# A change to a kernel

A Trainium2 kernel in raw Bass. Each change is traced through the code before it is run; then its result is given, and at the end why.

## The inputs

From the reference program:

~~~python
kernel_name = 'mk_conv_seq_d4_conv_nhwc768_r2_ee526c'
~~~

The reference program's inputs, by name, type and shape:

~~~text
x: float32 [2, 64, 64, 384]
L0_conv_w1: float32 [2, 8, 48, 48]
L0_conv_b1: float32 [2, 8, 48]
L0_conv_w2: float32 [2, 8, 48, 48]
L0_conv_b2: float32 [2, 8, 48]
L1_conv_ln1_g: float32 [384]
L1_conv_ln1_b: float32 [384]
L1_conv_ln2_g: float32 [384]
L1_conv_ln2_b: float32 [384]
L1_conv_w1: float32 [2, 8, 48, 48]
L1_conv_b1: float32 [2, 8, 48]
L1_conv_w2: float32 [2, 8, 48, 48]
L1_conv_b2: float32 [2, 8, 48]
L1_conv_mlp_w1: float32 [384, 1536]
L1_conv_mlp_b1: float32 [1536]
L1_conv_mlp_w2: float32 [1536, 384]
L1_conv_mlp_b2: float32 [384]
L2_conv_w1r: float32 [48, 48]
L2_conv_w1i: float32 [48, 48]
L2_conv_b1: float32 [48, 2]
L2_conv_w2r: float32 [48, 48]
L2_conv_w2i: float32 [48, 48]
L2_conv_b2: float32 [48, 2]
L3_conv_w1: float32 [8, 48, 48, 2]
L3_conv_b1: float32 [8, 48, 2]
L3_conv_w2: float32 [8, 48, 48, 2]
L3_conv_b2: float32 [8, 48, 2]
~~~

## The kernel

This version passes the check below. Parts that the changes do not touch are left out, as marked.

~~~python
from contextlib import ExitStack
import concourse.bass as bass
from concourse import mybir
ALU = mybir.AluOpType
ACT = mybir.ActivationFunctionType
F32 = mybir.dt.float32
F32R = mybir.dt.float32r
P = 128
BATCH, SIDE, CHANNELS = 2, 64, 384
BLOCKS, BLOCK = 8, 48
PAIR = 2 * BLOCK
PAIRS = CHANNELS // PAIR
ROWPAIRS = SIDE * SIDE // P
CHUNK = 4
CHUNKS = ROWPAIRS // CHUNK
HALF = SIDE // 2
HIDDEN = 4 * CHANNELS
KC, HC = CHANNELS // P, HIDDEN // P
TOKENS = 4 * P
TILES = BATCH * SIDE * SIDE // TOKENS
LAG = 2
WPART = 2 * CHANNELS
WPARTS = KC * HIDDEN // WPART
LAMBDA = 0.01
ONE_ROW = PAIR
ONE_GELU = 8.0
# ... lines 27 to 60 stand in the diff
        self.chain = chain_base
        self.n = len(self.groups)
        self.split = kh == SIDE
        self.skip = 0
# ... lines 65 to 69 left out
def first_of(i):
    return isinstance(i, int) and i == 0
# ... lines 72 to 74 left out
def make_layers():
    layers, base = [], 0
    for index, (kh, fwd, inv, act, shrink, norm) in enumerate([
            (SIDE, 1.0, 1.0 / (SIDE * SIDE), ACT.Relu, True, False),
            (HALF, 1.0 / SIDE, 1.0 / SIDE, ACT.Gelu, False, True),
            (SIDE, 1.0 / SIDE, 1.0 / SIDE, ACT.Relu, True, False),
            (SIDE, 1.0 / SIDE, 1.0 / SIDE, ACT.Relu, True, False)]):
        layers.append(Layer(index, kh, fwd, inv, act, shrink, norm, base))
# ... lines 83 to 86 left out
def build(nc, x, consts, spectral, ln1, lncol_in, cols, w1, w2, b2, out):
    layers = make_layers()
    with ExitStack() as ctx:
        def sb(name, shape):
            return ctx.enter_context(nc.sbuf_tensor(name, shape, F32))
        def sbr(name, shape):
            return ctx.enter_context(nc.sbuf_tensor(name, shape, F32R))
        def sem(name):
            return ctx.enter_context(nc.semaphore(name))
        after = [nc.dram_tensor(f"after_{n}", (BATCH, SIDE * SIDE, CHANNELS), F32).ap() for n in range(4)]
        layer_in = [x, after[0], after[2], after[3]]
        layer_out = [after[0], after[1], after[3], out]
        UNIT = ROWPAIRS * PAIR
        const = sb("const", [P, C_COLS])
# ... lines 101 to 103 left out
        colp = sb("colp", [P, HC + 2 * KC])
        stat = sb("stat", [P, 4, 6])
        mv = sb("mv", [P, BATCH * ROWPAIRS, 2])
        rstd = sb("rstd", [P, BATCH * ROWPAIRS])
        mv2 = sb("mv2", [P, 2, 4, 2])
        rstd2 = sb("rstd2", [P, 2, 4])
        power = sb("power", [P, 1])
# ... lines 111 to 116 stand in the diff
            def sb(name, shape, dtype=F32):
                return scope.enter_context(nc.sbuf_tensor(name, shape, dtype))
            with nc.sbuf_tensor("wraw", [P, WPART], F32) as wraw, \
                    nc.sbuf_tensor("st", [P, BATCH * ROWPAIRS, PAIRS, 6], F32) as st:
                pass
            sb("early", [P, 2 * 4 * CHANNELS])
# ... lines 123 to 130 stand in the diff
            h = sb("h", [P, 2, 2, 2 * P])
            clamp = sb("clamp", [P, 4 * PAIR])
            u = sb("u", [P, 2, 2, 2 * PAIR])
            v = sb("v", [P, SIDE, 2, HALF])
            vth, vtl = sb("vth", [P, 2, CHUNK * PAIR], F32R), sb("vtl", [P, 2, CHUNK * PAIR], F32R)
            wstage = sb("wstage", [P, 2, W_COLS])
            w = sb("w", [P, 2, W_COLS])
            wh, wl = sb("wh", [P, 2, ROWS], F32R), sb("wl", [P, 2, ROWS], F32R)
            xs = (sb("xs0", [P, UNIT]), xs1)
        with ExitStack() as scope:
            def sb(name, shape, dtype=F32):
                return scope.enter_context(nc.sbuf_tensor(name, shape, dtype))
# ... lines 143 to 145 left out
            xh = sb("xh", [P, 2, 4, CHANNELS])
            om = sb("om", [P, 2, 4, CHANNELS])
            mt = sb("mt", [P, KC, TOKENS])
            mth, mtl = sb("mth", [P, 2, KC, TOKENS], F32R), sb("mtl", [P, 2, KC, TOKENS], F32R)
# ... lines 150 to 158 stand in the diff
        basis_high, basis_low = sem("basis_high"), sem("basis_low")
        x_loaded = [[sem(f"x_loaded{b}{part}") for part in range(PARTS)] for b in range(BATCH)]
        stored = [[sem(f"stored{b}{part}") for part in range(PARTS)] for b in range(BATCH)]
        w_loaded, w_ready = sem("w_loaded"), sem("w_ready")
        f1_done, t_done, f2_done, m1_done = sem("f1_done"), sem("t_done"), sem("f2_done"), sem("m1_done")
        m2_done, f5_done, tt_done, f6_done = sem("m2_done"), sem("f5_done"), sem("tt_done"), sem("f6_done")
        y_ready, z_ready, zf_ready, h_ready = sem("y_ready"), sem("z_ready"), sem("zf_ready"), sem("h_ready")
# ... lines 166 to 172 stand in the diff
        wpart_loaded, wpart_high, wpart_low = sem("wpart_loaded"), sem("wpart_high"), sem("wpart_low")
        m_loaded = [sem("m_loaded0"), sem("m_loaded1")]
        m_stored = [sem("m_stored0"), sem("m_stored1")]
        st2_done, mv2_ready, rs2_step, rstd2_ready = sem("st2_done"), sem("mv2_ready"), sem("rs2_step"), sem("rstd2_ready")
        xh_ready, skip_ready = sem("xh_ready"), sem("skip_ready")
        turned, mt_ready, mt_high, mt_low = sem("turned"), sem("mt_ready"), sem("mt_high"), sem("mt_low")
        mm1_done, g_ready, g_high, g_low = sem("mm1_done"), sem("g_ready"), sem("g_high"), sem("g_low")
        mm2_done, om_ready = sem("mm2_done"), sem("om_ready")
        def basis(col, width=P):
            return const[:, col:col + width]
# ... lines 183 to 185 left out
        ident = basis(C_ID)
# ... lines 187 to 197 left out
        def tile_view(a, n):
            return a.rearrange("b (n j p) c -> p (b n) j c", p=P, j=4)[:, bass.ds(n, 1)].rearrange("p o j c -> p (o j) c")
        block = ctx.enter_context(nc.Block())
        @block.sync
# ... lines 202 to 208 stand in the diff
                sp.dma_start(part_buffer(xs[b], part),
                             part_view(layer_in[L.index], b, i, part)).then_inc(x_loaded[b][part], 16)
            def spectral_layer(L, loaded, following):
                if not loaded:
                    for part in range(PARTS):
                        load_part(L, 0, 0, part)
                    sp.dma_start(const[:, C_D2:], consts[:, C_D2:]).then_inc(s_const, 16)
# ... lines 216 to 218 left out
                if L.index == 0:
                    split_loads(0)
                def body(i, last):
                    if not last or following:
                        sp.wait_ge(w_ready, W_STEPS * (PAIRS * L.index + 1) + i * W_STEPS)
                        load_weights(following if last else L, 0 if last else i + 1)
                    for b in range(BATCH):
                        if L.index == 1 and last and b == 1:
                            for part in range(PARTS):
                                sp.wait_ge(stored[0][part], 16 * PAIRS * (L.index + 1))
                            for r in range(2):
                                sp.dma_start(xm[:, r], tile_view(after[1], r)).then_inc(m_loaded[r], 16)
                        for part in range(PARTS):
                            sp.wait_ge(res_ready, CHUNKS * (L.units + b) + PART_CHUNKS * (part + 1) + i * (2 * CHUNKS))
# ... lines 233 to 236 left out
                            elif following:
                                sp.wait_ge(stored[b][part], 16 * (PAIRS * L.index + 1))
# ... lines 239 to 242 left out
            def split_loads(matrix):
                for m in range(WPARTS):
                    if matrix or m:
                        sp.wait_ge(wpart_low, matrix * WPARTS + m)
                    if matrix == 0:
                        src = w1[m // 2 * P:(m // 2 + 1) * P, m % 2 * WPART:(m % 2 + 1) * WPART]
                    else:
                        src = w2[2 * m * P:2 * (m + 1) * P, :].rearrange("(k p) n -> p k n", p=P)
                    dst = wraw[:, :] if matrix == 0 else wraw[:, :].rearrange("p (k n) -> p k n", k=2)
                    sp.dma_start(dst, src).then_inc(wpart_loaded, 16)
                if matrix:
                    sp.dma_start(lnrow[:, :, :], ln1.rearrange("a c -> (a c)").partition_broadcast(P)
                                 .rearrange("p (a c) -> p a c", a=2)).then_inc(s_wts, 16)
                    sp.dma_start(lncol[0:PAIR, :, :], lncol_in).then_inc(s_wts, 16)
                    sp.dma_start(colp[:, :], cols).then_inc(s_wts, 16)
            def token_mlp_moves():
                for part in range(PARTS):
                    sp.wait_ge(stored[1][part], 16 * PAIRS * 2)
                sp.dma_start(b2row[:, :], b2.partition_broadcast(P)).then_inc(s_wts, 16)
                def body(i, last):
                    for r in range(2):
                        if last and r == 1:
                            for n in range(2):
                                sp.wait_ge(m_stored[n], 16 * TILES // (2 * BATCH))
# ... lines 267 to 269 left out
                        sp.wait_ge(om_ready, 4 * (r + 1) + i * 8)
                        sp.dma_start(tile_view(after[2], 2 * i + r), om[:, r]).then_inc(m_stored[r], 16)
                        if not last:
                            sp.dma_start(xm[:, r], tile_view(after[1], 2 * i + (2 + r))).then_inc(m_loaded[r], 16)
                iterate(sp, TILES // 2, body)
                for r in range(2):
                    sp.wait_ge(m_stored[r], 16 * TILES // 2)
# ... lines 277 to 283 left out
            for b in range(BATCH):
                for part in range(PARTS):
                    sp.wait_ge(stored[b][part], 16 * PAIRS * 4)
        @block.tensor
        def _(pe):
            pe.wait_ge(s_first, 16)
            def f1(L, b, i, k):
                if L.norm:
                    pe.wait_ge(centred, CHUNKS * b + k + 1 + i * (2 * CHUNKS))
                    src = res[:, b]
                else:
                    if k % PART_CHUNKS == 0:
                        pe.wait_ge(x_loaded[b][k // PART_CHUNKS], 16 * (PAIRS * L.index + 1) + i * 16)
                    src = xs[b]
                if k >= 2:
                    pe.wait_ge(y_ready, CHUNKS * (L.units + b) + k - 1 + i * (2 * CHUNKS))
                for j in range(CHUNK):
                    r = CHUNK * k + j
                    mm = pe.matmul(ps[0:PAIR, F1_BANKS[k % 2], j * P:(j + 1) * P],
                                   src[:, r * PAIR:(r + 1) * PAIR], basis(C_D1), start=True, stop=True)
                mm.then_inc(f1_done, 1)
            def post(L, b, i, t, beside):
                base = CHUNKS * (L.units + b)
                if t == 0:
                    pe.wait_ge(v_ready, L.chain + (b + 1) * L.n + i * (2 * L.n))
                    if beside:
                        pe.wait_ge(y_ready, base + 2 * CHUNKS - 1 + i * (2 * CHUNKS))
                    elif L.norm:
                        pe.wait_ge(mt_ready, KC)
                def to_frequencies():
                    if t < CHUNKS:
                        for j in range(CHUNK):
                            r = 2 * (CHUNK * t + j)
                            mm = pe.transpose(ps[:, TT_BANKS[t], j * PAIR:(j + 1) * PAIR],
                                              v[0:PAIR, r:r + 2].rearrange("p a b c -> p (a b c)"),
                                              ident[0:PAIR, 0:PAIR])
                        mm.then_inc(tt_done, 1)
                def to_columns():
                    k = t - POST_SKEW
                    if k >= 0:
# ... lines 324 to 326 left out
                        for m, (d, data) in enumerate([(d6h, vth), (d6h, vtl), (d6l, vth)]):
                            mm = pe.matmul(ps[:, F6_BANKS[k % 2], 0:CHUNK * PAIR], d[:, :], data[:, k % 2, :],
                                           start=m == 0, stop=m == 2)
                        mm.then_inc(f6_done, 1)
                for part in (to_frequencies, to_columns) if t == POST_SKEW else (to_columns, to_frequencies):
                    part()
            def turn(r, i, k):
                if k == 0:
                    pe.wait_ge(xh_ready, 4 * (r + 1) + i * 8)
                if k >= 2:
                    pe.wait_ge(mt_ready, KC * r + k - 1 + i * (2 * KC))
                for j in range(4):
                    mm = pe.transpose(ps[:, TURN_BANKS[k % 2], j * P:(j + 1) * P],
                                      xh[:, r, j, k * P:(k + 1) * P], ident)
                mm.then_inc(turned, 1)
            def chain(L, b, i, before, after):
                done = L.chain + b * L.n
                step = 2 * L.n
                if before:
                    before_done = CHUNKS * (before[0].units + before[1] + 1)
# ... lines 347 to 353 stand in the diff
                            pe.wait_ge(res_ready, before_done + before[2] * (2 * CHUNKS))
                        if k >= 1:
                            pe.wait_ge(v_ready, done + k + i * step)
                        for half, pos, col, width, to, first, final in L.groups[k][4]:
                            mm = pe.matmul(ps[0:PAIR, F5_BANK, to:to + width],
# ... lines 359 to 365 stand in the diff
                            pe.wait_ge(res_ready, before_done - 1 + before[2] * (2 * CHUNKS))
                        npos = L.groups[k][2]
                        to = ps[:, M2_BANK, 0:npos * 2 * PAIR].rearrange("p (a q n c) -> p a q n c", a=2, q=npos, n=2)
                        for pos in range(npos):
                            for n in range(2):
                                mm = pe.matmul(to[:, :, pos, n], h[0:ROWS, k % 2, n, pos * P:(pos + 1) * P],
# ... lines 372 to 378 stand in the diff
                        else:
                            pe.wait_ge(zf_ready, done + k + 1 + i * step)
                        if k == 0 and b == 0:
                            pe.wait_ge(w_ready, W_STEPS * (PAIRS * L.index + 1) + i * W_STEPS)
                        width = L.groups[k][2] * P
                        for n in range(2):
# ... lines 385 to 413 stand in the diff
                            post(*before, p, True)
                    k = t
                    if k < L.n:
                        if k == 0:
                            if L.norm:
                                pe.wait_ge(shifted, b + 1 + i * 2)
                            else:
                                pe.wait_ge(y_ready, CHUNKS * (L.units + b + 1) + i * (2 * CHUNKS))
                        s0, slots = L.groups[k][0:2]
                        for j in range(slots):
                            mm = pe.transpose(ps[:, T_BANK, j * PAIR:(j + 1) * PAIR],
                                              y[0:PAIR, s0 + j].rearrange("p a b -> p (a b)"),
                                              ident[0:PAIR, 0:PAIR])
                        mm.then_inc(t_done, 1)
                    if before and t < len(POST_BESIDE):
                        for p in POST_BESIDE[t][1]:
                            post(*before, p, True)
# ... lines 431 to 438 stand in the diff
                        f1(L, 0, 0, k)
                    if L.index > 0:
                        pe.wait_ge(om_ready, 4 * TILES)
# ... lines 442 to 444 left out
                def body(i, last):
                    before = (previous, 1, PAIRS - 1) if first_of(i) else (L, 1, i - 1)
                    after = (L, 0, i + 1) if not last else (following, 0, 0)
                    chain(L, 0, i, before if before[0] else None, (L, 1, i))
                    chain(L, 1, i, (L, 0, i), after if after[0] else None)
# ... lines 450 to 453 left out
            def token_mlp():
                def first(r, i, n):
                    if n == 0:
                        pe.wait_ge(mt_low, KC * (r + 1) + i * (2 * KC))
                    if n >= 2:
                        pe.wait_ge(g_ready, HC * r + n - 1 + i * (2 * HC))
                    for k in range(KC):
                        at = slice(k * HIDDEN + n * P, k * HIDDEN + (n + 1) * P)
                        for m, (a, b) in enumerate([(w1h, mth), (w1h, mtl), (w1l, mth)]):
                            mm = pe.matmul(ps[:, MM1_BANKS[n % 2], :], a[:, at], b[:, r, k, :],
                                           start=k == 0 and m == 0, stop=k == KC - 1 and m == 2)
                    mm.then_inc(mm1_done, 1)
                def second(r, i, n):
# ... lines 467 to 469 left out
                    at = slice(n * CHANNELS, (n + 1) * CHANNELS)
                    for j in range(4):
                        part = slice(j * P, (j + 1) * P)
                        for m, (a, b) in enumerate([(gh, w2h), (gh, w2l), (gl, w2h)]):
                            mm = pe.matmul(ps[:, MM2_BANKS[j], 0:CHANNELS], a[:, n % 4, part], b[:, at],
                                           start=n == 0 and m == 0, stop=n == HC - 1 and m == 2)
                        if n == HC - 1:
                            mm.then_inc(mm2_done, 1)
                def tile(r, i, following):
                    for t in range(HC + LAG):
                        if t < HC:
                            first(r, i, t)
                        if 0 <= t - TURN_AT < KC and following:
                            turn(*following, t - TURN_AT)
# ... lines 484 to 496 left out
        def _(act):
            def f1(L, b, i, k):
                act.wait_ge(f1_done, CHUNKS * (L.units + b) + k + 1 + i * (2 * CHUNKS))
                r = 2 * CHUNK * k
# ... lines 501 to 507 stand in the diff
                act.activation(to, src, ACT.Identity, scale=gcol[0:PAIR, 0:1]).then_inc(y_ready, 1)
                if k == CHUNKS - 1:
                    act.wait_ge(y_ready, CHUNKS * (L.units + b + 1) + i * (2 * CHUNKS))
                    act.activation(y[0:PAIR, 0, 0, :], y[0:PAIR, 0, 0, :], ACT.Identity,
                                   bias=gcol[0:PAIR, 1:2]).then_inc(shifted, 1)
            def post(L, b, i, t):
                if t < CHUNKS:
# ... lines 515 to 517 left out
                    act.activation(vth[:, t % 2, :], ps[:, TT_BANKS[t], 0:CHUNK * PAIR],
                                   ACT.Copy).then_inc(vt_high, 1)
            def turn(r, i, k):
                act.wait_ge(turned, KC * r + k + 1 + i * (2 * KC))
                act.activation(mt[:, k, :], ps[:, TURN_BANKS[k % 2], :], ACT.Identity,
                               scale=colp[:, HC + k:HC + k + 1],
                               bias=colp[:, HC + KC + k:HC + KC + k + 1]).then_inc(mt_ready, 1)
            def chain(L, b, i, before, after):
                done = L.chain + b * L.n
                step = 2 * L.n
                if before:
# ... lines 529 to 542 stand in the diff
                        for n in range(2):
# ... lines 544 to 555 stand in the diff
                            post(*before, p)
                    k = t
                    if k < L.n:
                        act.wait_ge(t_done, done + k + 1 + i * step)
                        n = L.groups[k][1] * PAIR
                        act.activation(z[:, k % 2, 0:n], ps[:, T_BANK, 0:n], ACT.Copy).then_inc(z_ready, 1)
                    if before and t < len(POST_BESIDE):
                        for p in POST_BESIDE[t][1]:
                            post(*before, p)
# ... lines 565 to 574 stand in the diff
                        act.activation(wpart(w1h, w2h, n), wraw[:, :], ACT.Copy).then_inc(wpart_high, 1)
            def spectral_layer(L, previous, following):
                if not previous:
                    for k in range(CHUNKS):
                        f1(L, 0, 0, k)
                def body(i, last):
                    before = (previous, 1, PAIRS - 1) if first_of(i) else (L, 1, i - 1)
                    after = (L, 0, i + 1) if not last else (following, 0, 0)
                    chain(L, 0, i, before if before[0] else None, (L, 1, i))
                    chain(L, 1, i, (L, 0, i), after if after[0] else None)
# ... lines 585 to 588 left out
            def token_mlp():
                def first(r, i, n):
                    act.wait_ge(mm1_done, HC * r + n + 1 + i * (2 * HC))
                    wait_past(act, g_low, HC * r + n - 1 + i * (2 * HC))
                    act.activation(g[:, n % 2, :], ps[:, MM1_BANKS[n % 2], :], ACT.Gelu,
                                   bias=colp[:, n:n + 1]).then_inc(g_ready, 1)
                    act.wait_ge(g_ready, HC * r + n + 1 + i * (2 * HC))
                    act.activation(gh[:, n % 4, :], g[:, n % 2, :], ACT.Copy).then_inc(g_high, 1)
                def tile(r, i, following):
                    for t in range(HC):
                        first(r, i, t)
                        if 0 <= t - TURN_AT < KC and following:
                            turn(*following, t - TURN_AT)
# ... lines 602 to 606 left out
            spectral_layer(layers[0], None, layers[1])
            spectral_layer(layers[1], layers[0], None)
            token_mlp()
            spectral_layer(layers[2], None, layers[3])
# ... lines 611 to 616 stand in the diff
            dve.tensor_tensor(d6l[:, :], basis(C_D6), d6h[:, :], ALU.subtract).then_inc(basis_low, 1)
            def chain(L, b, i, before, last):
                done = L.chain + b * L.n
                step = 2 * L.n
                urgent = L.norm or last
                shrunk = done - L.skip
                if before:
# ... lines 624 to 630 stand in the diff
                        if L.shrink:
                            dve.tensor_scalar(clamp[:, 0:2 * n], ps[:, M2_BANK, 0:2 * n], LAMBDA, -LAMBDA,
                                              ALU.min, ALU.max).then_inc(clamped, 1)
                            dve.wait_ge(clamped, shrunk + k + 1 + i * step)
                        for half in range(2):
                            rows = slice(half * SIDE, (half + 1) * SIDE)
                            for ri in range(2):
                                at = slice(ri * n, (ri + 1) * n)
                                to = u[ri * SIDE:(ri + 1) * SIDE, k % 2, half, 0:n]
                                if L.shrink:
                                    ins = dve.tensor_tensor(to, ps[rows, M2_BANK, at], clamp[rows, at], ALU.subtract)
# ... lines 642 to 660 stand in the diff
                    if before and before[0].index == 0:
                        if urgent:
                            start = AGGREGATE_AT[L.index] - CHUNKS // 2 + 1
                            chunks = range(2 * (t - start), 2 * (t - start) + 2)
# ... lines 665 to 670 left out
            def beside(L, b, i, last, t):
                if L.index == 0 and first_of(i) and t in SPLIT_STEPS:
                    split(b * WPARTS + SPLIT_STEPS[t])
                if L.norm:
                    unit = (1, i) if b == 0 else None if last else (0, i + 1)
                else:
                    unit = (0, 0) if L.index == 0 and last and b == 1 else None
                if unit:
                    if first_of(unit[1]) and t == AGGREGATE_AT[L.index]:
                        aggregate(unit[0])
                    n = t - (L.n - 1)
                    if 0 <= n < CHUNKS // 2:
                        centre(*unit, 2 * n)
                        centre(*unit, 2 * n + 1)
# ... lines 685 to 691 stand in the diff
                dve.tensor_tensor(wpart(w1l, w2l, n), wraw[:, :], wpart(w1h, w2h, n),
                                  ALU.subtract).then_inc(wpart_low, 1)
            def aggregate(b):
                dve.wait_ge(st_done, (2 * PAIRS - 1 + b) * ROWPAIRS)
                for r in range(b * ROWPAIRS, (b + 1) * ROWPAIRS):
                    dve.bn_aggr(mv[:, r, :], st[:, r].rearrange("p a b -> p (a b)")).then_inc(mv_ready, 1)
            def centre(b, i, k):
# ... lines 699 to 702 left out
                if k == 0:
                    if first_of(i):
                        dve.wait_ge(mv_ready, (b + 1) * ROWPAIRS)
                        dve.wait_ge(rstd_ready, b + 1)
                for r in range(k * CHUNK, (k + 1) * CHUNK):
                    at, row = slice(r * PAIR, (r + 1) * PAIR), b * ROWPAIRS + r
                    ins = dve.tensor_scalar(res[:, b, at], xs[b][:, at], mv[:, row, 0:1], rstd[:, row:row + 1],
                                            ALU.subtract, ALU.mult)
                ins.then_inc(centred, 1)
            def post(L, b, i, t):
                base = CHUNKS * (L.units + b)
                k = t - POST_SKEW
                if k == 0:
                    if L.norm:
                        dve.wait_ge(sum_ready, b + 1 + i * 2)
                    else:
                        for part in range(PARTS):
                            dve.wait_ge(x_loaded[b][part], 16 * (PAIRS * L.index + 1) + i * 16)
                    if not L.norm and not (L.index == 0 and first_of(i)):
                        for part in range(PARTS):
                            dve.wait_ge(stored[b][part], 16 * PAIRS * L.index + i * 16)
                if k >= 0:
                    dve.wait_ge(f6_done, base + k + 1 + i * (2 * CHUNKS))
                    at = slice(k * CHUNK * PAIR, (k + 1) * CHUNK * PAIR)
                    dve.tensor_tensor(res[:, b, at], ps[:, F6_BANKS[k % 2], 0:CHUNK * PAIR], xs[b][:, at],
                                      ALU.add).then_inc(res_ready, 1)
                if t < CHUNKS:
                    dve.wait_ge(vt_high, base + t + 1 + i * (2 * CHUNKS))
                    dve.tensor_tensor(vtl[:, t % 2, :], ps[:, TT_BANKS[t], 0:CHUNK * PAIR], vth[:, t % 2, :],
                                      ALU.subtract).then_inc(vt_low, 1)
# ... lines 733 to 745 left out
            def normalise(r, i):
                dve.wait_ge(mv2_ready, 4 * (r + 1) + i * 8)
                dve.wait_ge(rstd2_ready, r + 1 + i * 2)
                for j in range(4):
                    dve.tensor_scalar(xh[:, r, j, :], xm[:, r, j, :], mv2[:, r, j, 0:1], rstd2[:, r, j:j + 1],
                                      ALU.subtract, ALU.mult).then_inc(xh_ready, 1)
            def split_input(r, i, k):
                dve.wait_ge(mt_ready, KC * r + k + 1 + i * (2 * KC))
                dve.tensor_copy(mth[:, r, k, :], mt[:, k, :]).then_inc(mt_high, 1)
                dve.wait_ge(mt_high, KC * r + k + 1 + i * (2 * KC))
                dve.tensor_tensor(mtl[:, r, k, :], mt[:, k, :], mth[:, r, k, :],
                                  ALU.subtract).then_inc(mt_low, 1)
# ... lines 758 to 768 left out
            def token_mlp():
                def split_hidden(r, i, n):
                    dve.wait_ge(g_high, HC * r + n + 1 + i * (2 * HC))
                    dve.tensor_tensor(gl[:, n % 4, :], g[:, n % 2, :], gh[:, n % 4, :],
                                      ALU.subtract).then_inc(g_low, 1)
# ... lines 774 to 783 left out
                def tile(r, i, following):
                    for t in range(HC):
                        split_hidden(r, i, t)
                        if following:
# ... lines 788 to 791 left out
                            if 0 <= t - TURN_AT < KC:
# ... lines 793 to 804 left out
        def _(pool):
            pool.memset(power[:, :], -0.5).then_inc(rs_step, 1)
            pool.memset(eps[:, :], LN_EPS).then_inc(rs_step, 1)
            pool.wait_ge(s_const, 16)
            def weights(L, i):
                pool.wait_ge(w_loaded, 16 * (PAIRS * L.index + 1) + i * 16)
# ... lines 811 to 836 stand in the diff
                pool.tensor_tensor(gcol[0:PAIR, :], lncol[0:PAIR, bass.ds(i, 1), :].rearrange("p o a -> p (o a)"),
                                   const[0:PAIR, C_SIGN + 3:C_SIGN + 5], ALU.mult).then_inc(gcol_ready, 1)
            def gain(b, i):
                rv = res[:, b, :].rearrange("p (r c) -> p r c", c=PAIR)
                gain = lnrow[:, 0:1, bass.ds(i * PAIR, PAIR)].to_broadcast([P, ROWPAIRS, PAIR])
                pool.wait_ge(f1_done, CHUNKS * (layers[1].units + b + 1) + i * (2 * CHUNKS))
                pool.tensor_tensor(rv, rv, gain, ALU.mult).then_inc(gained, 1)
            def residual(b, i):
                xv = xs[b][:, :].rearrange("p (r c) -> p r c", c=PAIR)
                rv = res[:, b, :].rearrange("p (r c) -> p r c", c=PAIR)
                shift = lnrow[:, 1:2, bass.ds(i * PAIR, PAIR)].to_broadcast([P, ROWPAIRS, PAIR])
# ... lines 848 to 851 left out
            def spectral_layer(L, previous, following):
                def body(i, last):
                    if L.norm:
                        gain(1, i)
                        residual(1, i)
                    if not last:
                        if L.norm:
# ... lines 859 to 876 left out
            def root(b):
                at = slice(b * ROWPAIRS, (b + 1) * ROWPAIRS)
                pool.wait_ge(mv_ready, (b + 1) * ROWPAIRS)
                pool.tensor_tensor(rstd[:, at], mv[:, at, 1], eps[:, :].to_broadcast([P, ROWPAIRS]), ALU.add).then_inc(rs_step, 1)
                pool.wait_ge(rs_step, 3 + b)
                pool.tensor_tensor(rstd[:, at], rstd[:, at], power[:, :].to_broadcast([P, ROWPAIRS]), ALU.pow).then_inc(rstd_ready, 1)
            def token_mlp():
                def root2(r, i):
                    pool.wait_ge(mv2_ready, 4 * (r + 1) + i * 8)
                    pool.tensor_tensor(rstd2[:, r, :], mv2[:, r, :, 1], eps[:, :].to_broadcast([P, 4]), ALU.add).then_inc(rs2_step, 1)
                    pool.wait_ge(rs2_step, r + 1 + i * 2)
                    pool.tensor_tensor(rstd2[:, r, :], rstd2[:, r, :], power[:, :].to_broadcast([P, 4]), ALU.pow).then_inc(rstd2_ready, 1)
# ... lines 889 to 900 left out
def host_constants():
    import numpy as np
    n, f = np.arange(SIDE), 2 * np.pi / SIDE
    half = np.arange(HALF)
    col = np.stack([np.cos(f * np.outer(n, half)), -np.sin(f * np.outer(n, half))], 1)
    col[:, 1, 0] = (-1.0) ** n
    d1 = np.kron(np.eye(2), col.reshape(SIDE, SIDE))
    inv = 2 * col.transpose(1, 2, 0)
    inv[:, 0] /= 2
    d6 = np.kron(np.eye(2), inv.reshape(SIDE, SIDE))
    c, s = np.cos(f * np.outer(n, n)), np.sin(f * np.outer(n, n))
    o = np.zeros((SIDE, SIDE))
    d2 = np.block([[c, -s], [s, c]])
    d2a, d2b = np.block([[c, -s], [o, o]]), np.block([[o, o], [c, -s]])
    d5 = np.block([[c, s], [-s, c]])
    d5a = np.block([[c, o], [-s, o]])
    def pair(first):
        m = np.zeros((2, 2, HALF, 2, 2 * SIDE))
# ... lines 919 to 937 stand in the diff
    t[:, ONE_ROW, BIAS] = one
    return t
def kernel(**inputs):
    import numpy as np
    import concourse.bacc as bacc
    from concourse.bass_utils import run_bass_kernel_spmd
    a = {k: np.asarray(t) for k, t in inputs.items()}
    def all_blocks(t):
        return np.broadcast_to(t, (BLOCKS,) + t.shape)
    spectral = np.stack([
# ... lines 948 to 955 left out
    arrays = {
        "x": a["x"].reshape(BATCH, SIDE * SIDE, CHANNELS),
# ... lines 958 to 974 left out
~~~

## The check

Each version is built for the chip and then run in the instruction-level simulator with its race detector on. The run must end, and the outputs must be finite and agree with the reference within bounds. A version can fail by a data race, a semaphore race, a deadlock, NaN or inf, wrong values, a read of memory that it has not written, or a refusal by the build. The simulator fills memory that was never written with NaN and refuses most reads of bytes that still belong to an earlier tile.

## Change 1, to the kernel above

~~~diff
--- before.py
+++ after.py
@@ -27,34 +27,35 @@
 LN_EPS = 1e-5
 (C_D1, C_ID, C_D2, C_D2A, C_D2B, C_D5, C_D6) = [P * n for n in range(7)]
 C_D5P, C_D5P0, C_SIGN = 7 * P, 9 * P, 11 * P
-C_COLS = C_SIGN + 5
+C_COLS = C_SIGN + 6
 ROWS = PAIR + 1
+MIX = SIDE + BLOCK
 SECOND, BIAS = ROWS, ROWS + PAIR
 W_COLS = BIAS + 1
 PARTS = 4
 PART_CHUNKS = CHUNKS // PARTS
 W_STEPS = 8
-STAGES = 6
+STAGES = 5
 POST_SKEW = 2
 POST_STEPS = CHUNKS + POST_SKEW
-POST_BESIDE = (((), (2,)), ((3,), (4, 5)), ((6,), (7,)), ((8, 9), ()))
-F1_BESIDE = ((0,), (1,), (2, 3), (4, 5, 6), (7,))
+POST_BESIDE = (((), (2, 3)), ((4,), (5, 6)), ((7,), (8, 9)))
+F1_BESIDE = ((0, 1), (2, 3), (4, 5, 6), (7,))
 class Layer:
     def __init__(self, index, kh, forward, inverse, act, shrink, norm, chain_base):
         self.index, self.kh = index, kh
         self.forward, self.inverse = forward, inverse
         self.act, self.shrink, self.norm = act, shrink, norm
         if kh == SIDE:
-            self.groups = [(0, 1, 1, [(0, SIDE, C_D2A, [0]), (SIDE, SIDE, C_D2B, [0])],
+            self.groups = [(0, 1, 1, [(0, C_D2A), (0, C_D2B)],
                             [(0, 0, C_D5, SIDE, 0, True, True), (1, 0, C_D5, SIDE, SIDE, True, True)])]
             for s in range(1, HALF, 4):
                 n = min(4, HALF - s)
-                self.groups.append((s, n, 2, [(0, SIDE, C_D2, [0, 2]), (SIDE, SIDE, C_D2, [1, min(3, n - 1)])],
+                self.groups.append((s, n, 2, [(j, C_D2) for j in range(n)],
                                     [(j % 2, j // 2, C_D5, P, j * P, True, True) for j in range(n)]))
         else:
             self.groups = []
             for s in range(0, HALF, 4):
-                rows = [(j * HALF, HALF, C_D2A if s + j == 0 else C_D2, [j]) for j in range(4)]
+                rows = [(j, C_D2A if s + j == 0 else C_D2) for j in range(4)]
                 items = [(j, 0, C_D5P0 if s + j == 0 else C_D5P, 2 * P, 2 * j * P, True, True) for j in range(2)]
                 self.groups.append((s, 4, 1, rows, items))
         self.units = index * 2 * PAIRS
@@ -111,6 +112,7 @@
         eps = sb("eps", [P, 1])
         counts = sb("counts", [P, 4])
         d6h, d6l = sbr("d6h", [P, P]), sbr("d6l", [P, P])
+        z = sb("z", [P, 2, 4 * PAIR + SIDE - BLOCK])
         w1h, w1l = sbr("w1h", [P, KC * HIDDEN]), sbr("w1l", [P, KC * HIDDEN])
         w2h, w2l = sbr("w2h", [P, KC * HIDDEN]), sbr("w2l", [P, KC * HIDDEN])
         with ExitStack() as scope:
@@ -123,8 +125,6 @@
             xs1 = sb("xs1", [P, UNIT])
             res = sb("res", [P, 2, UNIT])
             y = sb("y", [P, HALF, 2, SIDE])
-            z = sb("z", [P, 2, 4 * PAIR])
-            zs = sb("zs", [P, 2, 4 * PAIR])
             with nc.sbuf_tensor("zf", [P, 2, 2, 2 * P], F32) as zf:
                 pass
             zfh, zfl = sb("zfh", [P, 2, 2, 2 * P], F32R), sb("zfl", [P, 2, 2, 2 * P], F32R)
@@ -150,9 +150,9 @@
             gh = sb("gh", [P, 4, TOKENS], F32R)
             b2row = sb("b2row", [P, CHANNELS])
         ps = ctx.enter_context(nc.psum_tensor("ps", [P, 8, 512], F32))
-        T_BANK, F2_BANK, T2_BANK, M1_BANK, M2_BANK, F5_BANK = range(6)
+        T_BANK, F2_BANK, SPARE_BANK, M1_BANK, M2_BANK, F5_BANK = range(6)
         F1_BANKS = (6, 7)
-        TT_BANKS = (6, M1_BANK, 7, 6, M1_BANK, 7, 6, 7)
+        TT_BANKS = (6, SPARE_BANK, 7, 6, SPARE_BANK, 7, 6, 7)
         F6_BANKS = (M2_BANK, F5_BANK)
         TURN_BANKS, MM1_BANKS, MM2_BANKS = (6, 7), (4, 5), (0, 1, 2, 3)
         s_first, s_const, s_wts = sem("s_first"), sem("s_const"), sem("s_wts")
@@ -166,7 +166,7 @@
         zf_low = sem("zf_low")
         clamped, u_ready, v_ready = sem("clamped"), sem("u_ready"), sem("v_ready")
         vt_high, vt_low, res_ready = sem("vt_high"), sem("vt_low"), sem("res_ready")
-        t2_done, zs_ready = sem("t2_done"), sem("zs_ready")
+        z_padded = sem("z_padded")
         gcol_ready, shifted = sem("gcol_ready"), sem("shifted")
         centred, gained, ln_step, sum_ready = sem("centred"), sem("gained"), sem("ln_step"), sem("sum_ready")
         st_done, mv_ready, rs_step, rstd_ready = sem("st_done"), sem("mv_ready"), sem("rs_step"), sem("rstd_ready")
@@ -202,7 +202,7 @@
         def _(sp):
             sp.dma_start(const[:, 0:C_D2], consts[:, 0:C_D2]).then_inc(s_first, 16)
             def load_weights(L, i):
-                sp.dma_start(wstage[0:ROWS, :, :],
+                sp.dma_start(wstage[0:MIX, :, :],
                              spectral[L.index].rearrange("(g k) p n -> p g k n", k=2)[:, bass.ds(i, 1)]
                              .rearrange("p o k n -> p (o k) n")).then_inc(w_loaded, 16)
             def load_part(L, b, i, part):
@@ -347,7 +347,7 @@
                     for p in range(POST_SKEW):
                         post(*before, p, True)
                 for t in range(L.n + STAGES - 1):
-                    k = t - 5
+                    k = t - 4
                     if 0 <= k < L.n:
                         pe.wait_ge(u_ready, done + k + 1 + i * step)
                         if k == 0 and before:
@@ -359,7 +359,7 @@
                                            u[:, k % 2, half, pos * PAIR:(pos + 1) * PAIR],
                                            basis(col, width), start=first, stop=final)
                         mm.then_inc(f5_done, 1)
-                    k = t - 4
+                    k = t - 3
                     if 0 <= k < L.n:
                         pe.wait_ge(h_ready, 2 * (done + k + 1) + i * (2 * step))
                         if k == 0 and before:
@@ -372,7 +372,7 @@
                                                w[0:ROWS, n, SECOND:BIAS].rearrange("p (a c) -> p a c", a=2),
                                                start=True, stop=True)
                         mm.then_inc(m2_done, 1)
-                    k = t - 3
+                    k = t - 2
                     if 0 <= k < L.n:
                         if L.split:
                             pe.wait_ge(zf_low, done - L.skip + k + 1 + i * step)
@@ -385,29 +385,28 @@
                             to = ps[0:ROWS, M1_BANK, n * 2 * P:n * 2 * P + width]
                             parts = [(wh, zfh), (wh, zfl), (wl, zfh)] if L.split else [(w, zf)]
                             for m, (weight, data) in enumerate(parts):
-                                mm = pe.matmul(to, weight[0:PAIR, n, 0:ROWS], data[0:PAIR, k % 2, n, 0:width],
+                                mm = pe.matmul(to, weight[0:MIX, n, 0:ROWS], data[0:MIX, k % 2, n, 0:width],
                                                start=m == 0, stop=m == len(parts) - 1)
                         mm.then_inc(m1_done, 1)
-                    k = t - 2
-                    if 0 <= k < L.n:
-                        pe.wait_ge(zs_ready, done + k + 1 + i * step)
-                        for pos in range(L.groups[k][2]):
-                            for n in range(2):
-                                at, to = (2 * pos + n) * PAIR, (2 * n + pos) * P
-                                mm = pe.transpose(ps[0:PAIR, T2_BANK, to:to + P], zs[:, k % 2, at:at + PAIR], ident)
-                        mm.then_inc(t2_done, 1)
                     k = t - 1
                     if 0 <= k < L.n:
+                        if k == 0 and b == 0 and L.index == 0 and first_of(i):
+                            pe.wait_ge(z_padded, 1)
                         pe.wait_ge(z_ready, done + k + 1 + i * step)
-                        npos = L.groups[k][2]
-                        to = ps[:, F2_BANK, 0:npos * 2 * PAIR].rearrange("p (q n a c) -> p q n a c", q=npos, n=2, a=2)
-                        src = z[:, k % 2, :].rearrange("p (s n c) -> p s n c", n=2, c=BLOCK)
-                        for ri in range(2):
-                            for p0, rows, col, slots in L.groups[k][3]:
-                                stop = slots[-1] + 1
-                                by = slots[1] - slots[0] if len(slots) > 1 else 1
-                                mm = pe.matmul(to[p0:p0 + rows, :, :, ri], basis(col + ri * SIDE, rows),
-                                               src[:, slots[0]:stop:by], start=True, stop=True)
+                        if k >= 1:
+                            if L.split:
+                                pe.wait_ge(zf_low, done - L.skip + k + i * step)
+                            else:
+                                pe.wait_ge(zf_ready, done + k + i * step)
+                        rows = SIDE if L.split else HALF
+                        for n in range(2):
+                            for j, (slot, col) in enumerate(L.groups[k][3]):
+                                at = slot * PAIR + n * BLOCK
+                                src = z[:, k % 2, at:at + SIDE]
+                                to = n * 2 * P + j * rows
+                                for ri in range(2):
+                                    mm = pe.matmul(ps[ri * SIDE:(ri + 1) * SIDE, F2_BANK, to:to + rows], src,
+                                                   basis(col + ri * SIDE, rows), start=True, stop=True)
                         mm.then_inc(f2_done, 1)
                     if before and t < len(POST_BESIDE):
                         for p in POST_BESIDE[t][0]:
@@ -431,8 +430,8 @@
                     if after and t >= L.n:
                         for p in F1_BESIDE[t - L.n]:
                             f1(*after, p)
-                    if L.norm and not after and 0 <= t - L.n - 2 < KC:
-                        turn(0, 0, t - L.n - 2)
+                    if L.norm and not after and 0 <= t - L.n - 1 < KC:
+                        turn(0, 0, t - L.n - 1)
             def spectral_layer(L, previous, following):
                 if not previous:
                     for k in range(CHUNKS):
@@ -501,7 +500,7 @@
                 to = y[0:PAIR].rearrange("p k a r -> p r a k")[:, r:r + 2 * CHUNK]
                 src = ps[0:PAIR, F1_BANKS[k % 2], :].rearrange("p (r a k) -> p r a k", a=2, k=HALF)
                 if not L.norm:
-                    act.activation(to, src, ACT.Copy).then_inc(y_ready, 1)
+                    act.activation(to, src, ACT.Copy, scale=L.forward).then_inc(y_ready, 1)
                     return
                 if k == 0 and b == 0:
                     act.wait_ge(gcol_ready, 1 + i)
@@ -529,14 +528,14 @@
                     for p in range(POST_SKEW):
                         post(*before, p)
                 for t in range(L.n + STAGES - 1):
-                    k = t - 5
+                    k = t - 4
                     if 0 <= k < L.n:
                         act.wait_ge(f5_done, done + k + 1 + i * step)
                         s0, slots = L.groups[k][0:2]
                         act.activation(v[0:PAIR].rearrange("p r a k -> p k a r")[:, s0:s0 + slots],
                                        ps[0:PAIR, F5_BANK, 0:slots * P].rearrange("p (k a r) -> p k a r", a=2, r=SIDE),
                                        ACT.Copy, scale=L.inverse).then_inc(v_ready, 1)
-                    k = t - 3
+                    k = t - 2
                     if 0 <= k < L.n:
                         act.wait_ge(m1_done, done + k + 1 + i * step)
                         width = L.groups[k][2] * P
@@ -544,12 +543,12 @@
                             act.activation(h[0:ROWS, k % 2, n, 0:width],
                                            ps[0:ROWS, M1_BANK, n * 2 * P:n * 2 * P + width],
                                            L.act, bias=w[0:ROWS, n, BIAS:W_COLS]).then_inc(h_ready, 1)
-                    k = t - 2
+                    k = t - 1
                     if 0 <= k < L.n:
-                        act.wait_ge(t2_done, done + k + 1 + i * step)
+                        act.wait_ge(f2_done, done + k + 1 + i * step)
                         width = L.groups[k][2] * P
-                        act.activation((zfh if L.split else zf)[0:PAIR, k % 2, :, 0:width],
-                                       ps[0:PAIR, T2_BANK, :].rearrange("p (n m) -> p n m", n=2)[:, :, 0:width],
+                        act.activation((zfh if L.split else zf)[0:MIX, k % 2, :, 0:width],
+                                       ps[0:MIX, F2_BANK, :].rearrange("p (n m) -> p n m", n=2)[:, :, 0:width],
                                        ACT.Copy).then_inc(zf_ready, 1)
                     if before and t < len(POST_BESIDE):
                         for p in POST_BESIDE[t][0]:
@@ -565,10 +564,10 @@
                     if after and t >= L.n:
                         for p in F1_BESIDE[t - L.n]:
                             f1(*after, p)
-                    if L.norm and not after and 0 <= t - L.n - 2 < KC:
-                        if t == L.n + 2:
+                    if L.norm and not after and 0 <= t - L.n - 1 < KC:
+                        if t == L.n + 1:
                             act.wait_ge(s_wts, 48)
-                        turn(0, 0, t - L.n - 2)
+                        turn(0, 0, t - L.n - 1)
                     if L.index == 0 and first_of(i) and t in SPLIT_STEPS:
                         n = b * WPARTS + SPLIT_STEPS[t]
                         act.wait_ge(wpart_loaded, 16 * (n + 1))
@@ -611,6 +610,7 @@
             spectral_layer(layers[3], layers[2], None)
         @block.vector
         def _(dve):
+            dve.memset(z[:, :, :], 0.0).then_inc(z_padded, 1)
             dve.wait_ge(s_const, 16)
             dve.tensor_copy(d6h[:, :], basis(C_D6)).then_inc(basis_high, 1)
             dve.wait_ge(basis_high, 1)
@@ -624,7 +624,7 @@
                     for p in range(POST_SKEW):
                         post(*before, p)
                 for t in range(L.n + STAGES - 1):
-                    k = t - 4
+                    k = t - 3
                     if 0 <= k < L.n:
                         dve.wait_ge(m2_done, done + k + 1 + i * step)
                         n = L.groups[k][2] * PAIR
@@ -642,19 +642,13 @@
                                 else:
                                     ins = dve.tensor_copy(to, ps[rows, M2_BANK, at])
                         ins.then_inc(u_ready, 1)
-                    k = t - 2
+                    k = t - 1
                     if 0 <= k < L.n and L.split:
                         dve.wait_ge(zf_ready, done + k + 1 + i * step)
                         width = L.groups[k][2] * P
-                        dve.tensor_tensor(zfl[0:PAIR, k % 2, :, 0:width],
-                                          ps[0:PAIR, T2_BANK, :].rearrange("p (n m) -> p n m", n=2)[:, :, 0:width],
-                                          zfh[0:PAIR, k % 2, :, 0:width], ALU.subtract).then_inc(zf_low, 1)
-                    k = t - 1
-                    if 0 <= k < L.n:
-                        dve.wait_ge(f2_done, done + k + 1 + i * step)
-                        n = L.groups[k][2] * 2 * PAIR
-                        dve.tensor_scalar(zs[:, k % 2, 0:n], ps[:, F2_BANK, 0:n],
-                                          L.forward, None, ALU.mult).then_inc(zs_ready, 1)
+                        dve.tensor_tensor(zfl[0:MIX, k % 2, :, 0:width],
+                                          ps[0:MIX, F2_BANK, :].rearrange("p (n m) -> p n m", n=2)[:, :, 0:width],
+                                          zfh[0:MIX, k % 2, :, 0:width], ALU.subtract).then_inc(zf_low, 1)
                     if before and t < len(POST_BESIDE):
                         for p in POST_BESIDE[t][0] + POST_BESIDE[t][1]:
                             post(*before, p)
@@ -685,7 +679,7 @@
                 elif L.norm:
                     if t == L.n - 1:
                         statistics(0, 0)
-                    if t == L.n + 1:
+                    if t == L.n:
                         normalise(0, 0)
             def split(n):
                 dve.wait_ge(wpart_high, n + 1)
@@ -811,26 +805,26 @@
                 wait_past(pool, m2_done, L.chain + i * (2 * L.n))
                 real = C_SIGN + (1 if L.act == ACT.Gelu else 0)
                 imag = SECOND + BLOCK
-                src, to = wstage[0:ROWS], w[0:ROWS]
+                src, to = wstage[0:MIX], w[0:MIX]
                 pool.tensor_tensor(to[:, :, 0:BLOCK], src[:, :, 0:BLOCK],
-                                   const[0:ROWS, C_SIGN:C_SIGN + 1].unsqueeze(1).to_broadcast([ROWS, 2, BLOCK]),
+                                   const[0:MIX, C_SIGN + 5:C_SIGN + 6].unsqueeze(1).to_broadcast([MIX, 2, BLOCK]),
                                    ALU.mult).then_inc(w_ready, 1)
                 pool.tensor_copy(to[:, :, BLOCK:ROWS], src[:, :, BLOCK:ROWS]).then_inc(w_ready, 1)
-                pool.tensor_scalar(to[:, :, SECOND:imag], src[:, :, SECOND:imag], const[0:ROWS, real:real + 1], None,
+                pool.tensor_scalar(to[:, :, SECOND:imag], src[:, :, SECOND:imag], const[0:MIX, real:real + 1], None,
                                    ALU.mult).then_inc(w_ready, 1)
                 if L.act == ACT.Gelu:
                     pool.tensor_scalar(to[:, :, imag:BIAS], src[:, :, imag:BIAS],
-                                       const[0:ROWS, C_SIGN + 2:C_SIGN + 3], None, ALU.mult).then_inc(w_ready, 1)
+                                       const[0:MIX, C_SIGN + 2:C_SIGN + 3], None, ALU.mult).then_inc(w_ready, 1)
                 else:
                     pool.tensor_copy(to[:, :, imag:BIAS], src[:, :, imag:BIAS]).then_inc(w_ready, 1)
                 pool.tensor_copy(to[:, :, BIAS:], src[:, :, BIAS:]).then_inc(w_ready, 1)
-                high = wh[0:PAIR]
-                pool.tensor_tensor(high[:, :, 0:BLOCK], src[0:PAIR, :, 0:BLOCK],
-                                   const[0:PAIR, C_SIGN:C_SIGN + 1].unsqueeze(1).to_broadcast([PAIR, 2, BLOCK]),
+                high = wh[0:MIX]
+                pool.tensor_tensor(high[:, :, 0:BLOCK], src[0:MIX, :, 0:BLOCK],
+                                   const[0:MIX, C_SIGN + 5:C_SIGN + 6].unsqueeze(1).to_broadcast([MIX, 2, BLOCK]),
                                    ALU.mult).then_inc(w_ready, 1)
-                pool.tensor_copy(high[:, :, BLOCK:ROWS], src[0:PAIR, :, BLOCK:ROWS]).then_inc(w_ready, 1)
+                pool.tensor_copy(high[:, :, BLOCK:ROWS], src[0:MIX, :, BLOCK:ROWS]).then_inc(w_ready, 1)
                 pool.wait_ge(w_ready, W_STEPS * (PAIRS * L.index + 1) - 1 + i * W_STEPS)
-                pool.tensor_tensor(wl[0:PAIR], to[0:PAIR, :, 0:ROWS], high, ALU.subtract).then_inc(w_ready, 1)
+                pool.tensor_tensor(wl[0:MIX], to[0:MIX, :, 0:ROWS], high, ALU.subtract).then_inc(w_ready, 1)
             def norm_columns(i):
                 if not first_of(i):
                     pool.wait_ge(shifted, i * 2)
@@ -919,19 +913,20 @@
         for slot, d in enumerate((first, d5)):
             m[:, slot, :, slot, :] = d.reshape(2, SIDE, 2 * SIDE)[:, :HALF]
         return m.reshape(P, 4 * SIDE)
-    sign = np.ones((P, 5))
+    sign = np.ones((P, 6))
     sign[BLOCK:PAIR, 0:2] = -1
     sign[ONE_ROW, 1:3] = 1 / ONE_GELU
-    sign[:, 4] = SIDE
+    sign[:, 3] = 1 / SIDE
+    sign[SIDE:SIDE + BLOCK, 5] = -1
     return np.concatenate([d1, np.eye(P), d2, d2a, d2b, d5, d6, pair(d5), pair(d5a), sign],
                           1).astype(np.float32)
 def pack_spectral(w1, b1, w2, b2, one):
     import numpy as np
-    t = np.zeros((BLOCKS, ROWS, W_COLS), np.float32)
+    t = np.zeros((BLOCKS, MIX, W_COLS), np.float32)
     for row in range(2):
         rows = slice(row * BLOCK, (row + 1) * BLOCK)
         for to in range(2):
-            t[:, rows, to * BLOCK:(to + 1) * BLOCK] = w1[row ^ to]
+            t[:, row * SIDE:row * SIDE + BLOCK, to * BLOCK:(to + 1) * BLOCK] = w1[row ^ to]
             t[:, rows, SECOND + to * BLOCK:SECOND + (to + 1) * BLOCK] = w2[row ^ to]
         t[:, ONE_ROW, SECOND + row * BLOCK:SECOND + (row + 1) * BLOCK] = b2[row]
         t[:, rows, BIAS] = b1[row]
~~~

### Trace

1. Hunks in order.
 - Constants: `C_COLS` +1, `MIX = 112`, `STAGES` 6 to 5, new `POST_BESIDE` and `F1_BESIDE`; group rows become (slot, column) pairs.
 - `z` leaves the scope, becomes persistent and 400 wide; `zs` goes.
 - `T2_BANK` becomes `SPARE_BANK`, used in `TT_BANKS` for `M1_BANK`.
 - Semaphores `t2_done`, `zs_ready` go; `z_padded` comes.
 - Weight load takes 112 rows.
 - PE: F5, M2, M1 move one step earlier; the T2 transposes go; F2 has z as stationary operand and writes channels on partitions.
 - `turn` moves one step earlier.
 - ACT: forward scale in `f1`; zf read from `F2_BANK`.
 - DVE: memset of `z`; zfl from `F2_BANK`; `normalise` earlier.
 - Pool: `MIX` rows, sign column 5. Host: sign columns and weight packing.

2. F2 shapes. `src = z[:, k % 2, at:at + SIDE]` is [128, 64], the basis [128, 64] or [128, 32], and the output 64 partitions at 0 or 64. The farthest slice is slot 3, n = 1: 336 to 400, exactly the row. The output's start partition is a legal column tile. Columns: n*256 + j*64, last 448 to 512, within one bank.

3. Does the slot order match what M1 and M2 expect? The old code put slot 0 at pos 0 row 0, slot 1 at pos 0 row 64, slots 2 and 3 at pos 1. New j*64 gives the same. In the norm layer j*32 equals the old `j * HALF`. Group 0 puts D2A at 0 and D2B at 64, as before.

4. The last split group starts at s = 29 with n = 3, so columns 192 to 256 of each half are not written by it, while ACT reads `0:width` = 256. Are these unwritten? Groups 1 to 7 wrote four slots into the same bank, so finite old values are there; F5 uses only j = 0..2, so they go nowhere.

5. Garbage rows: partitions 48 to 63 hold neighbouring channels. `pack_spectral` starts from zeros and fills rows `row * SIDE:row * SIDE + BLOCK`, so weight rows 48 to 63 are zero, also in wh and wl. Finite times zero is zero, provided z is finite. `ps[0:MIX]` is fully written, since both ri halves fill 64 partitions.

6. Signs and scales. `sign[SIDE:SIDE + BLOCK, 5] = -1` covers the imaginary rows 64 to 111 for the real output. Columns 1 and 2 still serve the second layer's rows 48 to 96. For the norm layer the old factor was 1 on gamma and 64 on beta, then 1/64 later; the new columns are 1/64 and 1. Other layers take `scale=L.forward`. All agree.

7. F2 bank reuse. PE at k >= 1 waits `zf_low` for k groups (split) or `zf_ready`. DVE reads after `zf_ready`, so ACT and DVE do not read the bank together. For k = 0 of a later chain, M1 of the last group had already waited on the last zf_low or zf_ready.

8. zf buffers: ACT at step t does h for t-2 (waits m1_done) before zf for t-1, whose buffer M1 read at t-3. Ordered. z: ACT writes k = t after waiting f2_done for t-1, so F2 of t-2 is past. `T_BANK`: PE waits z_ready for t-1 in F2 before transposing t.

9. Post schedule. Steps 2,3 / 4,5,6 / 7,8,9 at t = 0, 1, 2. F6 banks are `M2_BANK` and `F5_BANK`; M2 first runs at t = 3 and F5 at t = 4, each with a res_ready wait. Post 2 uses bank 7 only after the transpose at t = 0, which waits for all y of the unit. `SPARE_BANK` serves steps 1 and 4; at step 4 to_columns runs first, its wait standing in lines 324 to 326, left out. DVE, ACT and PE list the steps in the same order, so no cycle appears.

10. F1 beside: four entries for four tail steps. In the norm layer DVE centres chunks 0,1 at t = 7, then two per step; PE wants chunk 6 at t = 10, centred in DVE's t = 10 after u of k = 7, whose M2 precedes f1 on PE. No cycle. `turn` at t = 9, 10, 11 and `normalise` at t = 8 stay within the 12 steps. `SPLIT_STEPS` and `AGGREGATE_AT` stand in left-out lines.

11. Space and overlay: scope one shrinks by 6144 bytes per partition and `z` adds 3200 outside, so scope one falls and scope two grows by 3200. Scope two's overlay positions partly stand in left-out lines, so its new overlap with zfh and h cannot be settled from the print.

12. The new memset. `dve.memset(z[:, :, :], 0.0).then_inc(z_padded, 1)` writes both halves of z. Who waits on it? Only PE, before F2 of layer 0, i = 0, k = 0: `pe.wait_ge(z_padded, 1)`. That orders the memset before PE's read. The other writer is ACT: `act.activation(z[:, k % 2, 0:n], ps[:, T_BANK, 0:n], ACT.Copy)`.

13. Follow ACT's first write of z, t = 0, k = 0, columns 0 to 96 of half 0. It waits `t_done` 1. PE increments t_done at t = 0, while the z_padded wait comes at t = 1, later in PE's stream. PE's transposes wait y_ready 8, from ACT's f1, which waits f1_done, from PE's f1, which waits s_first and x_loaded, from SP loads. On the printed lines no DVE increment is in this chain; with `before` None there is no post either. The split at t = 0, if any, stands after the z write in ACT's step.

14. Is the second half also open? ACT's write for k = 1 comes after its wait on f2_done for k = 0, which PE issues after z_padded; that closes it. Only for the 96 columns of half 0 do the printed lines show no ordering between the writes by DVE and ACT. In time the memset lies at the start and the ACT write after loads and transforms, so values would most likely be right. The Trainium skill says engines run in parallel and order only through semaphores, so on the printed lines the pair is an unordered write against a write. Left-out ACT lines 602 to 606 precede the first layer call but by place close the MLP loop; a DVE wait there is not shown.

15. Weighing: arithmetic, banks, buffer reuse and the stage shift hold on the printed lines. The one open pair on the printed lines is the memset of z against ACT's first z copy, by those lines unordered on every schedule. The forecast is a data race reported there, with passing possible if the detector judges by overlap in time rather than by ordering.

Verdict before the run: it fails with a data race (chance of passing: 27 in 100).

### Result

The version passed the check. It also gave the right result on a Trainium2 chip.

## Why change 1 passed

A near version read memory that it had not written, or went out of bounds:

~~~text
RuntimeError: Attempt to read data for sbuf tensor z (id: 31) accessed memory that's potentially conflicting with
  - mth (line 142, 
~~~

From that version to this one:

~~~diff
--- before.py
+++ after.py
@@ -113,4 +113,5 @@
         counts = sb("counts", [P, 4])
         d6h, d6l = sbr("d6h", [P, P]), sbr("d6l", [P, P])
+        z = sb("z", [P, 2, 4 * PAIR + SIDE - BLOCK])
         w1h, w1l = sbr("w1h", [P, KC * HIDDEN]), sbr("w1l", [P, KC * HIDDEN])
         w2h, w2l = sbr("w2h", [P, KC * HIDDEN]), sbr("w2l", [P, KC * HIDDEN])
@@ -125,5 +126,4 @@
             res = sb("res", [P, 2, UNIT])
             y = sb("y", [P, HALF, 2, SIDE])
-            z = sb("z", [P, 2, 4 * PAIR + SIDE - BLOCK])
             with nc.sbuf_tensor("zf", [P, 2, 2, 2 * P], F32) as zf:
                 pass
~~~

One place that can break is the tail of each row of `z`. F2 now reads `src = z[:, k % 2, at:at + SIDE]`; for slot 3, n = 1 that is columns 336 to 400. The one printed ACT copy into `z` fills at most `0:n` with n = 384, so columns 384 to 400 rest on `dve.memset(z[:, :, :], 0.0)` alone, which runs once, at the start.

Between layers 1 and 2 `token_mlp` runs, with tensors of the second scope such as `mth`. In the near version `z` stood in the first scope, whose space that scope takes again. The refused read of `z` names `mth`, and the moved declaration is the only difference; the likely bytes, in a layer after the MLP, are ones that F2 reads before ACT has written them again: columns 96 to 112 in group 0 of a split layer, whose copy fills only 0 to 96 while slot 0, n = 1 reads 48 to 112, or the pad columns. The rule comes from the message and the stated check: the simulator refuses most reads of bytes that now belong to another tensor.

Here `z = sb("z", [P, 2, 4 * PAIR + SIDE - BLOCK])` stands beside `d6h`, outside both scopes, so nothing overlays it and the zeros last through all four layers. The pad meets zero weight rows, since `np.zeros((BLOCKS, MIX, W_COLS), np.float32)` and the fills after it leave rows 48 to 63 empty in the columns `0:ROWS` that M1 reads, so finite leftovers on a chip would likely do no harm (not run).

The trace in hindsight. The forecast in step 15 went wrong. The trace said the memset and ACT's first copy are "an unordered write against a write" "on every schedule", and took it that the check would report this. The run reported nothing, and the chip gave the right result. The printed lines show no semaphore between the two; step 14 itself noted that the memset lies early and ACT's write behind loads and transforms. Why the detector stayed silent is not shown.

The place missed is in steps 5 and 11. Step 5 closed "provided z is finite" without asking who holds columns 384 to 400 after the MLP, or columns 96 to 112 of half 0, which group 0 of a split layer reads but does not write. Step 11 listed `z` among the bytes "outside" but only counted space; its overlay doubt about `zfh` and `h` concerned other tensors. The single memset, the copy's `0:n`, the read up to column 400 and the two scopes were all printed, and show why `z` could not stay where it stood in the first scope.

To carry over. When a change reads padding that is cleared only once, check that no later scope reuses those bytes before the last read, and not just that the first read follows the clear.
